# A change to a kernel

A Trainium2 kernel in raw Bass. Each change is traced through the code before it is run; then its result is given, and at the end why.

## The inputs

From the reference program:

~~~python
kernel_name = 'mk_gnn_resnorm_d1_gnn_r8_b42399'
_drawn_inputs = setup_inputs
def setup_inputs(seed: int=0):
    np.random.seed(seed)
    _w = jnp.asarray
    def _rec_inputs():
        import jax
        import jax.numpy as jnp
        _gk = jax.random.key(seed)
        x = -0.000202 + 1 * jax.random.normal(jax.random.fold_in(_gk, 1), (12500, 128), jnp.float32)
        _s = jax.random.randint(jax.random.fold_in(_gk, 2), (200000,), 0, 12500, jnp.int32)
        _d = jax.random.randint(jax.random.fold_in(_gk, 3), (200000,), 0, 12500, jnp.int32)
        _loop = jnp.arange(12500, dtype=jnp.int32)
        src = jnp.concatenate([_s, _d, _loop])
        dst = jnp.concatenate([_d, _s, _loop])
        _o = jnp.argsort(dst, stable=True)
        src = src[_o]
        dst = dst[_o]
        return (x, src, dst)
    x, src, dst = _rec_inputs()
    def _L0_gnn_setup():
        import jax, jax.numpy as jnp
        import numpy as np
        N_NODES = 6250
        N_EDGES = 100000
        IN_FEAT = 128
        OUT_FEAT = 128
        key = jax.random.key(seed)
        ks = jax.random.split(key, 9)
        s = 1.0 / np.sqrt(IN_FEAT)
        return {'x': jax.random.normal(ks[0], (N_NODES, IN_FEAT), dtype=jnp.float32), 'src': jax.random.randint(ks[1], (N_EDGES,), 0, N_NODES), 'dst': jax.random.randint(ks[2], (N_EDGES,), 0, N_NODES), 'W1': jax.random.uniform(ks[3], (IN_FEAT, OUT_FEAT), jnp.float32, -s, s), 'b1': jax.random.uniform(ks[4], (OUT_FEAT,), jnp.float32, -s, s), 'W2': jax.random.uniform(ks[5], (OUT_FEAT, 1), jnp.float32, -s, s), 'b2': jax.random.uniform(ks[6], (1,), jnp.float32, -s, s), 'W4': jax.random.uniform(ks[7], (IN_FEAT, OUT_FEAT), jnp.float32, -s, s), 'b4': jax.random.uniform(ks[8], (OUT_FEAT,), jnp.float32, -s, s)}
    _L0_gnn_all = _L0_gnn_setup()
    _L0_gnn_in = {k: v for k, v in _L0_gnn_all.items() if k in ('W1', 'b1', 'W2', 'b2', 'W4', 'b4')}
    del _L0_gnn_all
    return {'x': x, 'src': src, 'dst': dst, 'L0_gnn_W1': _L0_gnn_in['W1'], 'L0_gnn_b1': _L0_gnn_in['b1'], 'L0_gnn_W2': _L0_gnn_in['W2'], 'L0_gnn_b2': _L0_gnn_in['b2'], 'L0_gnn_W4': _L0_gnn_in['W4'], 'L0_gnn_b4': _L0_gnn_in['b4']}
def setup_inputs(seed=0):
    import zlib
    import numpy as np
    out = dict(_drawn_inputs(seed))
    spreads = {}
    factors = {'L0_gnn_b1': 26.638}
    for name, (base, spread) in spreads.items():
        noise = np.random.default_rng([zlib.crc32(name.encode()), seed]).standard_normal(out[name].shape)
        drawn = base * np.exp(spread * noise) if base else spread * noise
        out[name] = jnp.asarray(drawn.astype(out[name].dtype))
    for name, factor in factors.items():
        out[name] = (out[name] * factor).astype(out[name].dtype)
    return out
~~~

## The kernel

This version passes the check below. Parts that the changes do not touch are left out, as marked.

~~~python
import concourse.bass as bass
from concourse import mybir
from contextlib import ExitStack
FP32 = mybir.dt.float32
BF16 = mybir.dt.bfloat16
I32 = mybir.dt.int32
ALU = mybir.AluOpType
ACT = mybir.ActivationFunctionType
AX = mybir.AxisListType
P = 128
F = 128
EPS = 1e-5
ROUND = 12582912.0
BT = 7
NB = 4
K = BT * NB
CHUNK = K * P
BATCH = BT * P
NEAR = 42
WK = 3 * NEAR
SW = F + 2
RB = 6
SLOTS = 4
DB = 2
HELD = 22
EARLY = 3
PACE = {10: 12, 13: 18, 16: 24}
PAIRS = (BT + 1) // 2
STEPS = 4
GT = 4
COLS = 8
BANKS = 7
STAGES = 4
GU = 4
ZR = 10
class Sizes:
    def __init__(self, nodes, edges):
        self.nodes, self.edges = nodes, edges
        self.chunks = edges // CHUNK
        self.batches = self.chunks * NB
        left = edges - self.chunks * CHUNK
        assert 0 < left <= BATCH
        self.left = left
        self.full_tiles = edges // P
        self.last_rows = edges - self.full_tiles * P
        assert 0 < self.last_rows < P
        self.tiles = self.full_tiles + 1
        self.tail_tiles = self.tiles - self.chunks * K
        self.last_base = nodes - P
        self.gp = max(n for n in range(1, P) if edges % (n * GU) == 0 and nodes % (n * GU) == 0)
        self.edge_turns = edges // (self.gp * GU)
        self.node_tiles = nodes // self.gp
        self.tp = max(n for n in range(1, P + 1) if nodes % (n * GT) == 0)
        self.each = nodes // self.tp
        self.groups = self.each // GT
        self.held = [(h + 1) * self.batches // (HELD + 1) for h in range(HELD)]
        assert min(b - a for a, b in zip([0] + self.held, self.held)) > PAIRS * STEPS and self.groups > 16
class Chain:
    def __init__(self, eng, sem, before):
        self.eng, self.sem, self.count = eng, sem, before
    def __call__(self, ins):
        ins.then_inc(self.sem, 1)
        self.count = self.count + 1
        self.eng.wait_ge(self.sem, self.count)
def wait(eng, sem, value):
    if value > 0:
        eng.wait_ge(sem, value)
def build(nc, x, src, dst, W1, b1, W2, b2, W4, b4, x_cols, x_turned, src_tiles, dst_tiles, firsts, out):
    z = Sizes(x.shape[0], src.shape[0])
    with ExitStack() as ctx:
        def sb(name, shape, dt=FP32):
            return ctx.enter_context(nc.sbuf_tensor(name, shape, dt))
        def ps(name, shape, dt=FP32):
            return ctx.enter_context(nc.psum_tensor(name, shape, dt))
        def sem(name):
            return ctx.enter_context(nc.semaphore(name))
        def sems(name, n):
            return [sem(f"{name}{i}") for i in range(n)]
        acc = nc.dram_tensor("acc", (z.nodes + P, F + 1), FP32, kind="Internal").ap()
        table = nc.dram_tensor("table", (z.nodes, 2 * F), FP32, kind="Internal").ap()
        parts_of = nc.dram_tensor("parts_of", (SLOTS, 3 * P, F), BF16, kind="Internal").ap()
# ... lines 82 to 94 left out
        before = sb("before", [P, P])
# ... lines 96 to 104 left out
        bad = sb("bad", [P, 1])
        arena = sb("arena", [P, RB * BT * 2 * F])
        gath = arena[:, :].rearrange("p (t f) -> p t f", f=2 * F)
        held_x = sb("held_x", [P, HELD * BT, F])
        held_u = sb("held_u", [P, BT, F])
        held_xT = sb("held_xT", [P, 2, P])
# ... lines 111 to 141 left out
        def in_arena(n):
            lo = taken[0]
            taken[0] = lo + n
            assert taken[0] <= RB * BT * 2 * F
            return arena[:, lo:lo + n]
        dst_at = in_arena(z.tiles).bitcast(I32)
        first_i = in_arena(z.batches + 1).bitcast(I32)
# ... lines 149 to 169 left out
        g_rows = in_arena(F + 1)
        g_acc = in_arena(F + 1)
        g_x = in_arena(F)
        g_xT = in_arena(P)
        g_lin = in_arena(F)
        g_mix = in_arena(F)
        ps_z = [ps(f"ps_z{n}", [P, 2 * GT, F]) for n in range(2)]
        ps_sum = ps("ps_sum", [P, 512])
        ps_win = ps("ps_win", [P, 512])
        ps_log = ps("ps_log", [P, 512])
        ps_hid = ps("ps_hid", [P, 512])
        ps_col = ps_win[:, 2 * F:2 * F + P]
        ps_group = [ps_z[0][:, 0:GT, :], ps_z[0][:, GT:2 * GT, :], ps_z[1][:, 0:GT, :], ps_z[1][:, GT:2 * GT, :]] + [
            bank[:, :].rearrange("p (t f) -> p t f", f=F) for bank in (ps_hid, ps_log, ps_sum)]
        ps_rel = [ps_z[n][:, 0:GT, :].rearrange("p t f -> p (t f)") for n in range(2)]
        def ps_wgt(g):
            lo = (g % 2) * BT
            return ps_log[:, lo:lo + tiles_of(g)]
        const_in = sem("const_in")
        w_in = sem("w_in")
        iota_done = sem("iota_done")
        const_chain = sem("const_chain")
        const_done = sem("const_done")
        src_in = sems("src_in", EARLY + 1)
        dst_in = sem("dst_in")
        first_in = sem("first_in")
        base_chain = sem("base_chain")
        base_ready = sem("base_ready")
        rel_ready = sem("rel_ready")
        col_placed = sem("col_placed")
        group_in = sems("group_in", COLS)
        turned = sem("turned")
        turn_copied = sem("turn_copied")
        table_out = sems("table_out", STAGES)
        window_in = sems("window_in", 3)
        win_ready = sem("win_ready")
        own_ready = sem("own_ready")
        win_read = sem("win_read")
        high_ready = sem("high_ready")
        rest_ready = sem("rest_ready")
        mid_ready = sem("mid_ready")
        low_ready = sem("low_ready")
        parts_out = sems("parts_out", 2)
        parts_in = sems("parts_in", 2 * NB)
        rows_of_dst_in = sems("rows_of_dst_in", 2)
        held_in = sem("held_in")
        heldT_ready = sem("heldT_ready")
        heldT_copied = sem("heldT_copied")
        held_u_ready = sem("held_u_ready")
        held_u_copied = sem("held_u_copied")
        x_copied = sem("x_copied")
        gathered = sems("gathered", RB)
        away_ready = sem("away_ready")
        hot_ready = sem("hot_ready")
        z_ready = sem("z_ready")
        z_read = sem("z_read")
        relu_ready = sem("relu_ready")
        logit_ready = sem("logit_ready")
        wgt_ready = sem("wgt_ready")
        wgt_col_ready = sem("wgt_col_ready")
        hot_en_ready = sem("hot_en_ready")
        scaled = sem("scaled")
        summed = sem("summed")
        sums_out = sem("sums_out")
        carry_ready = sem("carry_ready")
        rows_chain = sem("rows_chain")
        rows_done = sem("rows_done")
        norm_chain = sem("norm_chain")
        y_ready = sem("y_ready")
        y_out = sems("y_out", 2)
        judge_chain = sem("judge_chain")
        judged = sem("judged")
        total_ready = sem("total_ready")
        flag_chain = sem("flag_chain")
        flag_ready = sem("flag_ready")
        sp_gate = sem("sp_gate")
        act_gate = sem("act_gate")
        pool_gate = sem("pool_gate")
        dve_gate = sem("dve_gate")
        g_clear = sem("g_clear")
        g_cleared = sem("g_cleared")
        g_tile = sem("g_tile")
        g_ids_in = sems("g_ids_in", GU)
        g_x_in = sems("g_x_in", GU)
        g_added = sems("g_added", GU)
        g_node_in = sems("g_node_in", GU)
        g_node_out = sems("g_node_out", GU)
        (g_theta_ready, g_thetaT_ready, g_thetaT_copied, g_hid_ready, g_relu_ready, g_logit_ready,
         g_wgt_ready, g_terms_ready, g_dst_ready, g_spread, g_same_ready, g_to_ready, g_sum_ready,
         g_rows_ready, g_xT_ready, g_xT_copied, g_lin_ready, g_y_ready, g_chain, gn_chain) = [
            sem(name) for name in (
                "g_theta_ready", "g_thetaT_ready", "g_thetaT_copied", "g_hid_ready", "g_relu_ready",
                "g_logit_ready", "g_wgt_ready", "g_terms_ready", "g_dst_ready", "g_spread",
                "g_same_ready", "g_to_ready", "g_sum_ready", "g_rows_ready", "g_xT_ready",
                "g_xT_copied", "g_lin_ready", "g_y_ready", "g_chain", "gn_chain")]
        last_chunk = z.chunks - 1
        all_batches = z.batches + 1
        first_tiles = RB * BT
        def chunk_of(g):
            return min(g // NB, last_chunk)
        def chunk_and_place(g):
            return chunk_of(g), g - chunk_of(g) * NB
        def end_of(c):
            return all_batches if c == last_chunk else (c + 1) * NB
        def tiles_of(g):
            return z.tail_tiles if g == z.batches else BT
        held_no = {g: h for h, g in enumerate(z.held)}
        ringed = [g for g in range(all_batches) if g not in held_no]
        place = {g: n for n, g in enumerate(ringed)}
        def slot_of(g):
            return (place[g] % RB) * BT
        def landed(g):
            return 16 * (BT * (place[g] // RB) + tiles_of(g))
        def held_step(g):
            for h, at in enumerate(z.held):
                n = g - (z.held[h - 1] + 1 if h else 0)
                if g < at:
                    return (h, n // STEPS, n % STEPS) if 0 <= n < PAIRS * STEPS else None
            return None
        def pair(q):
            return range(2 * q, min(BT, 2 * q + 2))
        def wait_for_table(eng):
            for s in range(STAGES):
                eng.wait_ge(table_out[s], 16 * len(range(s, z.groups, STAGES)))
            eng.wait_ge(x_copied, 16 * z.groups)
        def by_chunk(a, k):
            return a[:, 0:z.chunks * k].rearrange("p (c k) -> p c k", k=k)
        def by_batch(a):
            return a[:, 0:z.chunks * K].rearrange("p (c k) -> p c k", k=BT)
        def spread_over(a, n, k):
            return a[:, 0:n].rearrange("p (c a) -> p c a", a=1).to_broadcast([P, n, k])
        def place_bases(dve):
            v = nc.vector
            link = Chain(dve, base_chain, 0)
            dve.wait_ge(first_in, 16)
            n, c = z.batches, z.chunks
            link(v.tensor_scalar(base_i[:, :], by_chunk(first_i, NB)[:, :, 0], z.last_base, None, ALU.min))
            v.tensor_tensor(by_chunk(near_off, NB), by_chunk(first_i, NB), spread_over(base_i, c, NB), ALU.subtract)
            link(v.tensor_tensor(near_off[:, n:n + 1], first_i[:, n:n + 1], base_i[:, c - 1:c], ALU.subtract))
            link(v.tensor_scalar(near_off[:, :], near_off[:, :], 0.0, float(P - NEAR), ALU.max, ALU.min))
            link(v.tensor_scalar(near_row[:, :], near_off[:, :], 3.0, None, ALU.mult))
            v.tensor_copy(base_f[:, :], base_i[:, :]).then_inc(base_ready, 1)
            dve.wait_ge(base_ready, 1)
            v.tensor_tensor(by_chunk(neg_ids, NB), by_chunk(near_off, NB), spread_over(base_f, c, NB), ALU.add)
            link(v.tensor_tensor(neg_ids[:, n:n + 1], near_off[:, n:n + 1], base_f[:, c - 1:c], ALU.add))
            v.tensor_scalar(neg_ids[:, :], neg_ids[:, :], node_no[:, :], -1.0, ALU.add, ALU.mult).then_inc(base_ready, 1)
            link(v.tensor_tensor(step[:, 1:c], base_f[:, 0:c - 1], base_f[:, 1:c], ALU.subtract))
        def place_rel(dve):
            v = nc.vector
            dve.wait_ge(dst_in, 16)
            lo = z.chunks * K
            v.tensor_tensor(by_chunk(rel, K), by_chunk(dst_at, K), spread_over(base_i, z.chunks, K), ALU.subtract)
            v.tensor_tensor(rel[:, lo:z.tiles], dst_at[:, lo:z.tiles],
                            base_i[:, last_chunk:z.chunks].to_broadcast([P, z.tiles - lo]), ALU.subtract)\
                .then_inc(rel_ready, 1)
            dve.wait_ge(rel_ready, 1)
        def in_table(a, k):
            return a.rearrange("(p i) f -> p i f", i=z.each)[:, k * GT:(k + 1) * GT, :]
        def load_group(sp, k):
            s = k % COLS
            sp.dma_start(group_cols[:, s, :, :], x_turned[:, k * GT:(k + 1) * GT, :]).then_inc(group_in[s], 16)
        def copy_x(sp, k):
            each = z.nodes // z.groups
            sp.dma_start(table[k * each:(k + 1) * each, F:2 * F], x[k * each:(k + 1) * each, :]).then_inc(x_copied, 16)
        def project_group(pe, k):
            s, bank = k % COLS, ps_group[k % BANKS]
            pe.wait_ge(group_in[s], 16 * (k // COLS + 1))
            wait(pe, turn_copied, k - BANKS + 1)
            for t in range(GT):
                last = nc.tensor.matmul(bank[0:z.tp, t, :], group_cols[:, s, t, :], w14[:, 0:F],
                                        start=True, stop=True)
            last.then_inc(turned, 1)
        def copy_group(act, k):
            s = k % STAGES
            act.wait_ge(turned, k + 1)
            wait(act, table_out[s], 16 * (k // STAGES))
            act.sem_inc(act_gate, 1)
            nc.scalar.copy(group_u[0:z.tp, s, :, :], ps_group[k % BANKS][0:z.tp, :, :]).then_inc(turn_copied, 1)
            act.wait_ge(turn_copied, k + 1)
            act.dma_start(in_table(table, k)[:, :, 0:F], group_u[0:z.tp, s, :, :]).then_inc(table_out[s], 16)
        def turn_held(pe, h, q):
            pe.wait_ge(held_in, 16 * BT * HELD)
            wait(pe, held_u_copied, h * PAIRS + q)
            for t, e in enumerate(pair(q)):
                last = nc.tensor.transpose(ps_hid[:, t * P:(t + 1) * P], held_x[:, h * BT + e, :], ident[:, :])
            last.then_inc(heldT_ready, 1)
        def copy_heldT(act, h, q):
            n = len(pair(q))
            act.wait_ge(heldT_ready, h * PAIRS + q + 1)
            wait(act, held_u_ready, h * PAIRS + q)
            nc.scalar.copy(held_xT[:, 0:n, :], ps_hid[:, 0:n * P].rearrange("p (t e) -> p t e", e=P))\
                .then_inc(heldT_copied, 1)
        def project_held(pe, h, q):
            pe.wait_ge(heldT_copied, h * PAIRS + q + 1)
            for t, e in enumerate(pair(q)):
                last = nc.tensor.matmul(ps_hid[:, (2 + t) * P:(3 + t) * P], held_xT[:, t, :], w14[:, 0:F],
                                        start=True, stop=True)
            last.then_inc(held_u_ready, 1)
        def copy_held(act, h, q):
            n = len(pair(q))
            act.wait_ge(held_u_ready, h * PAIRS + q + 1)
            if h:
                act.wait_ge(z_read, z.held[h - 1] + 1)
            nc.scalar.copy(held_u[:, 2 * q:2 * q + n, :],
                           ps_hid[:, 2 * P:(2 + n) * P].rearrange("p (t f) -> p t f", f=F)).then_inc(held_u_copied, 1)
        def load_parts(sp, g):
            buf = g % (2 * NB)
            row = sp.value_load(near_row[0:1, g:g + 1], min_val=0, max_val=3 * (P - NEAR))
            sp.dma_start(parts[0:WK, buf, :], parts_of[chunk_of(g) % SLOTS, bass.ds(row, WK), :])\
                .then_inc(parts_in[buf], 16)
        def store_parts(sp, c):
            sp.wait_ge(low_ready, c + 1)
            sp.sem_inc(sp_gate, 1)
            sp.dma_start(parts_of[c % SLOTS, :, :].rearrange("(p m) f -> p m f", m=3), stage[:, c % 2, :, :])\
                .then_inc(parts_out[c % 2], 16)
            sp.wait_ge(parts_out[c % 2], 16 * (c // 2 + 1))
            sp.sem_inc(sp_gate, 1)
            for g in range(c * NB, end_of(c)):
                load_parts(sp, g)
        def load_window(sp, c):
            base = sp.value_load(base_i[0:1, c:c + 1], min_val=0, max_val=z.last_base)
            sp.dma_start(winT[:, c % 2, :], x_cols[:, bass.ds(base, P)]).then_inc(window_in[c % 3], 16)
            sp.dma_start(window[:, c % 3, :], x[bass.ds(base, P), :]).then_inc(window_in[c % 3], 16)
        def store_result(sp, c):
            sp.wait_ge(y_ready, c + 1)
            if c:
                sp.wait_ge(y_out[(c - 1) % 2], 16 * ((c - 1) // 2 + 1))
            sp.sem_inc(sp_gate, 1)
            base = sp.value_load(base_i[0:1, c:c + 1], min_val=0, max_val=z.last_base)
            sp.dma_start(out[bass.ds(base, P), :], yout[:, c % 2, :]).then_inc(y_out[c % 2], 16)
        def load_src(sp, lo, hi, to):
            sp.dma_start(src_at[:, lo:hi], src_tiles[:, lo:hi]).then_inc(to, 16)
        def windows_sync(sp):
# ... lines 403 to 408 left out
            for k in range(COLS):
                load_group(sp, k)
            for h in range(EARLY + 1):
                lo = z.held[h - 1] * BT + BT if h else 0
                load_src(sp, lo, z.held[h] * BT if h < EARLY else z.tiles, src_in[EARLY])
            for to, what in ((w2[:, :], W2),
                             (b1_rows[:, :], b1.rearrange("(a o) -> a o", a=1).to_broadcast([P, F])),
                             (b4_rows[:, :], b4.rearrange("(a o) -> a o", a=1).to_broadcast([P, F])),
                             (w2_rows[:, :], W2.rearrange("f a -> a f").to_broadcast([P, F])),
                             (b1_col[:, :], b1.rearrange("(p a) -> p a", a=1)),
                             (b2_col[:, :], b2.rearrange("(a o) -> a o", a=1).to_broadcast([P, 1]))):
                sp.dma_start(to, what).then_inc(const_in, 16)
            sp.dma_start(dst_at[:, :], dst_tiles).then_inc(dst_in, 16)
            sp.wait_ge(base_ready, 1)
            sp.sem_inc(sp_gate, 1)
            load_window(sp, 0)
            for k in range(z.groups):
                copy_x(sp, k)
                if k + COLS < z.groups:
                    sp.wait_ge(turned, k + 1)
                    sp.sem_inc(sp_gate, 1)
                    load_group(sp, k + COLS)
            store_parts(sp, 0)
            for c in range(last_chunk + 1):
                if c < last_chunk:
                    wait(sp, rows_done, c - 1)
                    wait(sp, win_ready, c)
                    sp.sem_inc(sp_gate, 1)
                    load_window(sp, c + 1)
                    store_parts(sp, c + 1)
                if c:
                    store_result(sp, c - 1)
            store_result(sp, last_chunk)
            for q in range(2):
                sp.wait_ge(y_out[q], 16 * len(range(q, last_chunk + 1, 2)))
            sp.sem_inc(sp_gate, 1)
        def windows_gpsimd(pool):
            for h, g in enumerate(z.held):
                if h <= EARLY:
                    pool.wait_ge(src_in[h], 16 if h < EARLY else 16 * (EARLY + 1))
                    pool.sem_inc(pool_gate, 1)
                if h in PACE:
                    pool.wait_ge(turned, PACE[h])
                    pool.sem_inc(pool_gate, 1)
                for t in range(BT):
                    ids = bass.IndirectOffsetOnAxis(ap=src_at[:, g * BT + t:g * BT + t + 1], axis=0)
                    nc.gpsimd.indirect_dma_start(held_x[:, h * BT + t, :], None, x, ids).then_inc(held_in, 16)
            wait_for_table(pool)
            pool.wait_ge(judged, 1)
            pool.sem_inc(pool_gate, 1)
            for n, g in enumerate(ringed):
                if n >= RB:
                    pool.wait_ge(scaled, ringed[n - RB] + 1)
                    pool.sem_inc(pool_gate, 1)
                if n >= 3:
                    pool.wait_ge(z_ready, ringed[n - 3] + 1)
                    pool.sem_inc(pool_gate, 1)
                for t in range(tiles_of(g)):
                    ids = bass.IndirectOffsetOnAxis(ap=src_at[:, g * BT + t:g * BT + t + 1], axis=0)
                    nc.gpsimd.indirect_dma_start(gath[:, slot_of(g) + t, :], None, table, ids)\
                        .then_inc(gathered[place[g] % RB], 16)
        def windows_tensor(pe):
            def own_side(g):
                b, buf = g % 2, g % (2 * NB)
                wait(pe, relu_ready, g - 1)
                pe.wait_ge(parts_in[buf], 16 * (g // (2 * NB) + 1))
                pe.wait_ge(hot_ready, g + 1)
                for t in range(tiles_of(g)):
                    last = nc.tensor.matmul(ps_z[b][:, t, :], hot_ne[0:WK, b, t * P:(t + 1) * P],
                                            parts[0:WK, buf, :], start=True, stop=True)
                last.then_inc(z_ready, 1)
            def carry(c):
                pe.wait_ge(carry_ready, c)
                pe.wait_ge(sums_out, c)
                nc.tensor.matmul(ps_sum[:, 0:SW], carry_sel[:, c % 2, :], sums[:, :], start=True, stop=False)
            def add_up(g):
                b = g % 2
                stop = g + 1 == end_of(chunk_of(g))
                pe.wait_ge(hot_en_ready, g + 1)
                pe.wait_ge(scaled, g + 1)
                pe.wait_ge(wgt_col_ready, g + 1)
                for t in range(tiles_of(g)):
                    last = nc.tensor.matmul(ps_sum[:, 0:SW], hot_en[:, b, t, :], scaled_x[:, b, t, :],
                                            start=(g == 0 and t == 0), stop=(stop and t == tiles_of(g) - 1))
                last.then_inc(summed, 1)
            def project_window(c):
                pe.wait_ge(window_in[c % 3], 32 * (c // 3 + 1))
                wait(pe, win_read, c)
                nc.tensor.matmul(ps_win[:, 0:2 * F], winT[:, c % 2, :], w14[:, :], start=True, stop=True)\
                    .then_inc(win_ready, 1)
            pe.wait_ge(w_in, 16 * 2)
            for k in range(z.groups):
                project_group(pe, k)
                if k == z.groups // 2:
                    pe.wait_ge(col_placed, 1)
                    project_window(0)
            pe.wait_ge(turn_copied, z.groups)
            check_tensor(pe)
            own_side(0)
            for g in range(all_batches):
                c, j = chunk_and_place(g)
                if g + 1 < all_batches:
                    own_side(g + 1)
                if j == 0 and c < last_chunk:
                    pe.wait_ge(hot_en_ready, g + 1)
                    project_window(c + 1)
                if j == 0 and c:
                    carry(c)
                add_up(g)
                if held_step(g):
                    h, q, step_no = held_step(g)
                    if step_no == 0:
                        turn_held(pe, h, q)
                    if step_no == 2:
                        project_held(pe, h, q)
        def windows_scalar(act):
            def load_dst_rows(p):
                lo, hi = p * DB * BATCH, min(z.edges, (p + 1) * DB * BATCH)
                nc.scalar.dma_start(dst_rows[0:WK, p % 2, 0:hi - lo],
                                    dst[lo:hi].rearrange("(a e) -> a e", a=1).to_broadcast([WK, hi - lo]))\
                    .then_inc(rows_of_dst_in[p % 2], 16)
            def distance(g):
                b, p, lo = g % 2, g // DB, g % DB * BATCH
                n = tiles_of(g) * P if g < z.batches else z.left
                wait(act, hot_ready, g - 1)
                act.wait_ge(rows_of_dst_in[p % 2], 16 * (p // 2 + 1))
                nc.scalar.activation(away[0:WK, b, 0:n], dst_rows[0:WK, p % 2, lo:lo + n], ACT.Abs,
                                     bias=neg_ids[0:WK, g:g + 1]).then_inc(away_ready, 1)
            def one_hot(g):
                b = g % 2
                n = tiles_of(g) * P if g < z.batches else z.left
                wait(act, z_ready, g - 1)
                act.wait_ge(away_ready, g + 1)
                nc.scalar.activation(hot_ne[0:WK, b, 0:n], away[0:WK, b, 0:n], ACT.Relu, bias=ones_col[0:WK, :],
                                     scale=-1.0).then_inc(hot_ready, 1)
            def gate(g):
                b, n = g % 2, tiles_of(g)
                wait(act, summed, g - 1)
                act.wait_ge(logit_ready, g + 1)
                nc.scalar.activation(ps_wgt(g), logit[:, b, 0:n], ACT.Sigmoid, bias=b2_col[:, :])\
                    .then_inc(wgt_ready, 1)
                nc.scalar.activation(scaled_x[:, b, 0:n, F], logit[:, b, 0:n], ACT.Sigmoid, bias=b2_col[:, :])\
                    .then_inc(wgt_col_ready, 1)
            def high(c):
                act.wait_ge(own_ready, c + 1)
                wait(act, parts_out[c % 2], 16 * (c // 2))
                nc.scalar.copy(stage[:, c % 2, 0, :], own[:, :]).then_inc(high_ready, 1)
            def mid(c):
                act.wait_ge(rest_ready, c + 1)
                nc.scalar.copy(stage[:, c % 2, 1, :], rest[:, :]).then_inc(mid_ready, 1)
# ... lines 559 to 565 left out
                    mid(0)
            act.wait_ge(const_in, 16 * 6)
            act.wait_ge(base_ready, 2)
            for g in range(2):
                distance(g)
                one_hot(g)
            load_dst_rows(2)
            for g in range(all_batches):
                c, j = chunk_and_place(g)
                if j == 2 and c < last_chunk:
                    mid(c + 1)
                gate(g)
                if j == 1 and c < last_chunk:
                    high(c + 1)
                if g + 2 < all_batches:
                    distance(g + 2)
                    one_hot(g + 2)
                if g % DB == DB - 1 and (g + 3) // DB * DB + DB < all_batches:
                    load_dst_rows((g + 3) // DB + 1)
                if held_step(g):
                    h, q, step_no = held_step(g)
                    if step_no == 1:
                        copy_heldT(act, h, q)
                    if step_no == 3:
                        copy_held(act, h, q)
        def inverse_root(link):
            v = nc.vector
            link(v.tensor_scalar(var[:, :], mv[:, 1:2], EPS, None, ALU.add))
            v.tensor_scalar(neg_half[:, :], var[:, :], -0.5, None, ALU.mult)
            link(v.tensor_scalar(bits[:, :], var[:, :].bitcast(I32), 1, None, ALU.logical_shift_right))
            link(v.tensor_scalar(rstd[:, :].bitcast(I32), bits[:, :], -1.0, float(0x5F3759DF), ALU.mult, ALU.add))
            for _ in range(3):
                link(v.scalar_tensor_tensor(square[:, :], rstd[:, :], rstd[:, :], neg_half[:, :],
                                            ALU.mult, ALU.mult))
                link(v.scalar_tensor_tensor(rstd[:, :], square[:, :], 1.5, rstd[:, :], ALU.add, ALU.mult))
        ROWS, NORM = 4, 9
        def windows_vector(dve):
            v = nc.vector
            def difference(g):
                b, n = g % 2, tiles_of(g)
                dve.wait_ge(z_ready, g + 1)
                if g in held_no:
                    dve.wait_ge(held_u_copied, (held_no[g] + 1) * PAIRS)
                    u = held_u[:, 0:n, :]
                else:
                    dve.wait_ge(gathered[place[g] % RB], landed(g))
                    u = gath[:, slot_of(g):slot_of(g) + n, 0:F]
                v.tensor_tensor(ps_z[b][:, 0:n, :], ps_z[b][:, 0:n, :], u, ALU.subtract).then_inc(z_read, 1)
                dve.wait_ge(z_read, g + 1)
            def weigh(g):
                b, n = g % 2, tiles_of(g)
                wait(dve, logit_ready, g)
                v.scalar_tensor_tensor(diff[:, 0:n, :], ps_z[b][:, 0:n, :], 0.0,
                                       w2_rows[:, :].rearrange("p (a f) -> p a f", a=1).to_broadcast([P, n, F]),
                                       ALU.max, ALU.mult).then_inc(relu_ready, 1)
            def add_logit(g):
                b, n = g % 2, tiles_of(g)
                wait(dve, wgt_col_ready, g - 1)
                dve.wait_ge(relu_ready, g + 1)
                v.tensor_reduce(logit[:, b, 0:n], diff[:, 0:n, :], AX.X, ALU.add).then_inc(logit_ready, 1)
            def one_hot_rows(g):
                b, n, lo = g % 2, tiles_of(g), g * BT
                wait(dve, summed, g - 1)
                v.tensor_tensor(hot_en[:, b, 0:n, :],
                                ps_col.rearrange("p (a n) -> p a n", a=1).to_broadcast([P, n, P]),
                                rel[:, lo:lo + n].rearrange("p (t a) -> p t a", a=1).to_broadcast([P, n, P]),
                                ALU.is_equal).then_inc(hot_en_ready, 1)
            def scale_rows(g):
                b, n = g % 2, tiles_of(g)
                rows = held_x[:, held_no[g] * BT:held_no[g] * BT + n, :] if g in held_no else \
                    gath[:, slot_of(g):slot_of(g) + n, F:2 * F]
                dve.wait_ge(wgt_ready, g + 1)
                v.tensor_tensor(scaled_x[:, b, 0:n, 0:F], rows,
                                ps_wgt(g).rearrange("p (t a) -> p t a", a=1).to_broadcast([P, n, F]), ALU.mult)\
                    .then_inc(scaled, 1)
            def take_sums(c):
                dve.wait_ge(summed, end_of(c))
                v.tensor_copy(sums[:, :], ps_sum[:, 0:SW]).then_inc(sums_out, 1)
            def take_window(c):
                dve.wait_ge(win_ready, c + 1)
                wait(dve, low_ready, c)
                v.tensor_tensor(own[:, :], ps_win[:, 0:F], b1_rows[:, :], ALU.add).then_inc(own_ready, 1)
                wait(dve, rows_done, c - 2)
                v.tensor_tensor(lin[:, c % 3, :], ps_win[:, F:2 * F], b4_rows[:, :], ALU.add).then_inc(win_read, 1)
            def take_high(c):
                dve.wait_ge(high_ready, c + 1)
                v.tensor_tensor(rest[:, :], own[:, :], stage[:, c % 2, 0, :], ALU.subtract).then_inc(rest_ready, 1)
            def low(c):
                dve.wait_ge(mid_ready, c + 1)
                v.tensor_tensor(stage[:, c % 2, 2, :], rest[:, :], stage[:, c % 2, 1, :], ALU.subtract)\
                    .then_inc(low_ready, 1)
            def select_carry(c):
                v.tensor_scalar(carry_sel[:, c % 2, :], col_minus_row[:, :], step[:, c:c + 1], None,
                                ALU.is_equal).then_inc(carry_ready, 1)
            def finish_rows(c):
                link = Chain(dve, rows_chain, c * ROWS)
                dve.wait_ge(sums_out, c + 1)
                dve.wait_ge(win_read, c + 1)
                link(v.tensor_scalar(sw1[:, :], sums[:, F:F + 1], 1.0, None, ALU.add))
                link(v.scalar_tensor_tensor(mix[:, :], window[:, c % 3, :], sw1[:, :],
                                            sums[:, 0:F], ALU.mult, ALU.subtract))
# ... lines 667 to 669 left out
                link(v.bn_stats(stats[:, :], y[:, :]))
                dve.sem_inc(dve_gate, 1)
                link(v.bn_aggr(mv[:, :], stats[:, :]))
            def normalise(c):
                link = Chain(dve, norm_chain, c * NORM)
                inverse_root(link)
                dve.sem_inc(dve_gate, 1)
                wait(dve, y_out[c % 2], 16 * (c // 2))
                v.scalar_tensor_tensor(yout[:, c % 2, :], y[:, :], mv[:, 0:1], rstd[:, :].to_broadcast([P, F]),
                                       ALU.subtract, ALU.mult).then_inc(y_ready, 1)
            def judge(piece):
# ... lines 681 to 699 left out
                if piece == 3:
                    for w, (e, most) in enumerate(((0, P - 1.0), (2, P - 1.0), (3, NEAR - 1.0), (5, NEAR - 1.0), (6, 0.0))):
                        v.tensor_scalar(wrong[:, w:w + 1], extremes[:, e:e + 1], most, None, ALU.is_gt)
                    for w, (e, least) in enumerate(((1, 0.0), (2, 0.0), (4, 0.0), (5, 0.0), (7, -float(P)))):
                        v.tensor_scalar(wrong[:, 5 + w:6 + w], extremes[:, e:e + 1], least, None, ALU.is_lt)
                    v.tensor_scalar(wrong[:, 10:11], base_f[:, 0:1], 0.0, None, ALU.not_equal)
                    link(v.tensor_scalar(wrong[:, 11:12], base_f[:, last_chunk:z.chunks], float(z.last_base), None,
                                         ALU.not_equal))
                    v.tensor_reduce(bad[:, :], wrong[:, :], AX.X, ALU.add).then_inc(judged, 1)
# ... lines 709 to 742 left out
        JUDGE = (0, 2, 3, 4)
        def constants_gpsimd(pool):
            nc.gpsimd.iota(col_minus_row[:, :], [[1, P]], base=0, channel_multiplier=-1,
                           allow_small_or_imprecise_dtypes=True).then_inc(iota_done, 1)
            nc.gpsimd.iota(row_no[:, :], [[0, 1]], base=0, channel_multiplier=1,
                           allow_small_or_imprecise_dtypes=True).then_inc(iota_done, 1)
        def constants_vector(dve):
            v = nc.vector
            dve.wait_ge(iota_done, 2)
            link = Chain(dve, const_chain, 0)
            v.tensor_scalar(ident[:, :], col_minus_row[:, :], 0.0, None, ALU.is_equal)
            v.tensor_scalar(before[:, :], col_minus_row[:, :], 0.0, None, ALU.is_lt)
            v.tensor_scalar(ps_col, col_minus_row[:, :], row_no[:, :], None, ALU.add).then_inc(col_placed, 1)
            link(v.tensor_scalar(part_no[:, :], row_no[:, :], 1.0, 1.0 / 3.0, ALU.subtract, ALU.mult))
            link(v.tensor_scalar(node_no[:, :], part_no[:, :], ROUND, None, ALU.add))
            link(v.tensor_scalar(node_no[:, :], node_no[:, :], ROUND, None, ALU.subtract))
            v.memset(ones_col[:, :], 1.0)
            v.memset(scaled_x[:, :, :, F + 1:SW], 1.0)
            v.memset(hot_ne[:, :, :], 0.0)
            v.tensor_scalar(spare_row[:, :], row_no[:, :], float(z.nodes), None, ALU.add).then_inc(const_done, 1)
            dve.wait_ge(const_done, 1)
        def check_tensor(pe):
            pe.wait_ge(judged, 1)
            nc.tensor.matmul(ps_log[0:1, 0:1], bad[:, :], ones_col[:, :], start=True, stop=True)\
                .then_inc(total_ready, 1)
        def check_vector(dve):
            link = Chain(dve, flag_chain, 0)
            dve.wait_ge(total_ready, 1)
            link(nc.vector.tensor_scalar(flag_f[0:1, :], ps_log[0:1, 0:1], 1.0, None, ALU.min))
            nc.vector.tensor_copy(flag[0:1, :], flag_f[0:1, :]).then_inc(flag_ready, 1)
        G, tiles = z.gp, z.edge_turns * GU
        def edge_tiles(eng, tile):
            with eng.Fori(0, z.edge_turns) as i:
                for u in range(GU):
                    tile(i * GU + u, i, u)
        def node_tiles(eng, tile):
            with eng.Fori(0, z.node_tiles // GU) as i:
                for u in range(GU):
                    tile(i * GU + u, i, u)
        def general_sync(sp):
# ... lines 783 to 790 left out
            sp.wait_ge(g_cleared, 16 * (per // ZR + 1))
            sp.sem_inc(g_tile, 1)
            def edge(t, i, u):
                sp.wait_ge(g_tile, t + 1)
                sp.dma_start(g_src[0:G, :], src[bass.ds(t * G, G)].rearrange("(p a) -> p a", a=1))\
                    .then_inc(g_ids_in[u], 16)
                sp.dma_start(g_dst[0:G, :], dst[bass.ds(t * G, G)].rearrange("(p a) -> p a", a=1))\
                    .then_inc(g_ids_in[u], 16)
            def node(n, i, u):
                sp.dma_start(g_acc[0:G, :], acc[bass.ds(n * G, G), :]).then_inc(g_node_in[u], 16)
                sp.dma_start(g_x[0:G, :], x[bass.ds(n * G, G), :]).then_inc(g_node_in[u], 16)
                sp.wait_ge(g_y_ready, n + 1)
                sp.dma_start(out[bass.ds(n * G, G), :], yout[0:G, 0, :]).then_inc(g_node_out[u], 16)
                sp.wait_ge(g_node_out[u], 16 * (i + 1))
                sp.sem_inc(sp_gate, 1)
            edge_tiles(sp, edge)
            sp.wait_ge(g_tile, tiles + 1)
            node_tiles(sp, node)
        def general_gpsimd(pool):
            def edge(t, i, u):
                pool.wait_ge(g_ids_in[u], 32 * (i + 1))
                pool.sem_inc(pool_gate, 1)
                for to, ids in ((g_xs, g_src), (g_xd, g_dst)):
                    nc.gpsimd.indirect_dma_start(to[0:G, :], None, x,
                                                 bass.IndirectOffsetOnAxis(ap=ids[0:G, :], axis=0))\
                        .then_inc(g_x_in[u], 16)
                pool.wait_ge(g_rows_ready, t + 1)
                pool.sem_inc(pool_gate, 1)
                nc.gpsimd.indirect_dma_start(acc, bass.IndirectOffsetOnAxis(ap=g_to[0:G, :], axis=0),
                                             g_rows[0:G, :], None, compute_op=ALU.add)\
                    .then_inc(g_added[u], 16)
                pool.wait_ge(g_added[u], 16 * (i + 1))
                pool.sem_inc(g_tile, 1)
            edge_tiles(pool, edge)
        def general_tensor(pe):
            def edge(t, i, u):
# ... lines 827 to 842 left out
            def node(n, i, u):
                pe.wait_ge(g_node_in[u], 32 * (i + 1))
                nc.tensor.transpose(ps_rel[1][:, 0:G], g_x[0:G, :], ident[0:G, 0:G]).then_inc(g_xT_ready, 1)
                pe.wait_ge(g_xT_copied, n + 1)
                nc.tensor.matmul(ps_win[0:G, 0:F], g_xT[:, 0:G], w14[:, F:2 * F], start=True, stop=True)\
                    .then_inc(g_lin_ready, 1)
# ... lines 849 to 851 left out
            def edge(t, i, u):
                act.wait_ge(g_thetaT_ready, t + 1)
                nc.scalar.copy(g_thetaT[:, 0:G], ps_rel[1][:, 0:G]).then_inc(g_thetaT_copied, 1)
                act.wait_ge(g_hid_ready, t + 1)
                nc.scalar.activation(g_hidden[:, 0:G], ps_hid[:, 0:G], ACT.Relu, bias=b1_col[:, :])\
                    .then_inc(g_relu_ready, 1)
                act.wait_ge(g_logit_ready, t + 1)
                nc.scalar.activation(g_wgt[0:G, :], ps_log[0:G, 0:1], ACT.Sigmoid, bias=b2_col[0:G, :])\
                    .then_inc(g_wgt_ready, 1)
            def node(n, i, u):
                act.wait_ge(g_xT_ready, n + 1)
                nc.scalar.copy(g_xT[:, 0:G], ps_rel[1][:, 0:G]).then_inc(g_xT_copied, 1)
            edge_tiles(act, edge)
            node_tiles(act, node)
        def general_vector(dve):
            EDGE, NODE = 4, 14
# ... lines 868 to 871 left out
            def edge(t, i, u):
# ... lines 873 to 878 left out
                dve.wait_ge(g_spread, t + 1)
                v.tensor_scalar(g_same[0:G, 0:G], ps_rel[0][0:G, 0:G], g_dst_f[0:G, :], None, ALU.is_equal)\
                    .then_inc(g_same_ready, 1)
                dve.wait_ge(g_same_ready, t + 1)
# ... lines 883 to 889 left out
                dve.wait_ge(g_wgt_ready, t + 1)
                v.tensor_scalar(g_terms[0:G, 0:F], g_theta[0:G, :], g_wgt[0:G, :], None, ALU.mult)\
                    .then_inc(g_terms_ready, 1)
                dve.wait_ge(g_to_ready, t + 1)
                dve.wait_ge(g_sum_ready, t + 1)
                v.tensor_copy(g_rows[0:G, :], ps_sum[0:G, 0:F + 1]).then_inc(g_rows_ready, 1)
            def node(n, i, u):
# ... lines 897 to 903 left out
                link(v.bn_stats(stats[0:G, :], y[0:G, :]))
                dve.sem_inc(dve_gate, 1)
                link(v.bn_aggr(mv[0:G, :], stats[0:G, :]))
                inverse_root(link)
# ... lines 908 to 910 left out
            node_tiles(dve, node)
        def unless_placed(eng, general):
            eng.wait_ge(flag_ready, 1)
            asked = eng.value_load(flag[0:1, :], min_val=0, max_val=1)
            with eng.If(asked > 0):
                general(eng)
        block = ctx.enter_context(nc.Block())
        @block.sync
        def _(sp):
            windows_sync(sp)
            unless_placed(sp, general_sync)
        @block.gpsimd
        def _(pool):
            constants_gpsimd(pool)
            windows_gpsimd(pool)
            unless_placed(pool, general_gpsimd)
        @block.tensor
        def _(pe):
            pe.wait_ge(const_done, 1)
            windows_tensor(pe)
            unless_placed(pe, general_tensor)
        @block.scalar
        def _(act):
            act.wait_ge(const_done, 1)
            windows_scalar(act)
            unless_placed(act, general_scalar)
        @block.vector
        def _(dve):
            constants_vector(dve)
            windows_vector(dve)
            unless_placed(dve, general_vector)
_INS = ["x", "src", "dst", "L0_gnn_W1", "L0_gnn_b1", "L0_gnn_W2", "L0_gnn_b2", "L0_gnn_W4", "L0_gnn_b4"]
def lay_out(inputs):
# ... lines 944 to 953 left out
    arrays["in_firsts"] = _np.ascontiguousarray(dst[0::BATCH])
    return arrays
def kernel(**inputs):
    import concourse.bacc as _bacc
    from concourse import mybir as _mybir
    from concourse.bass_utils import run_bass_kernel_spmd as _run
    nc = _bacc.Bacc("TRN2", target_bir_lowering=False, num_devices=1)
    arrays = lay_out(inputs)
    args = [nc.dram_tensor(name, a.shape, _mybir.dt.from_np(a.dtype), kind="ExternalInput").ap()
            for name, a in arrays.items()]
    out = nc.dram_tensor("out", arrays["in_x"].shape, _mybir.dt.float32, kind="ExternalOutput").ap()
    build(nc, *args, out)
    r = _run(nc, [arrays], core_ids=[0])
    return r.results[0]["out"]
~~~

## The check

Each version is built for the chip and then run in the instruction-level simulator with its race detector on. The run must end, and the outputs must be finite and agree with the reference within bounds. A version can fail by a data race, a semaphore race, a deadlock, NaN or inf, wrong values, a read of memory that it has not written, or a refusal by the build. The simulator fills memory that was never written with NaN and refuses most reads of bytes that still belong to an earlier tile.

## Change 1, to the kernel above

~~~diff
--- before.py
+++ after.py
@@ -19,6 +19,7 @@
 NEAR = 42
 WK = 3 * NEAR
 SW = F + 2
+AHEAD = 3
 RB = 6
 SLOTS = 4
 DB = 2
@@ -212,13 +213,13 @@
         parts_out = sems("parts_out", 2)
         parts_in = sems("parts_in", 2 * NB)
         rows_of_dst_in = sems("rows_of_dst_in", 2)
-        held_in = sem("held_in")
+        held_in = sems("held_in", AHEAD)
         heldT_ready = sem("heldT_ready")
         heldT_copied = sem("heldT_copied")
         held_u_ready = sem("held_u_ready")
         held_u_copied = sem("held_u_copied")
         x_copied = sem("x_copied")
-        gathered = sems("gathered", RB)
+        gathered = sems("gathered", AHEAD)
         away_ready = sem("away_ready")
         hot_ready = sem("hot_ready")
         z_ready = sem("z_ready")
@@ -278,8 +279,12 @@
         place = {g: n for n, g in enumerate(ringed)}
         def slot_of(g):
             return (place[g] % RB) * BT
-        def landed(g):
-            return 16 * (BT * (place[g] // RB) + tiles_of(g))
+        def first_of(g):
+            return place[g] * BT
+        def wait_landed(eng, g):
+            end = first_of(g) + tiles_of(g)
+            for m in range(end - AHEAD, end):
+                eng.wait_ge(gathered[m % AHEAD], 16 * (m // AHEAD + 1))
         def held_step(g):
             for h, at in enumerate(z.held):
                 n = g - (z.held[h - 1] + 1 if h else 0)
@@ -348,7 +353,8 @@
             act.wait_ge(turn_copied, k + 1)
             act.dma_start(in_table(table, k)[:, :, 0:F], group_u[0:z.tp, s, :, :]).then_inc(table_out[s], 16)
         def turn_held(pe, h, q):
-            pe.wait_ge(held_in, 16 * BT * HELD)
+            for m in range(HELD * BT - AHEAD, HELD * BT):
+                pe.wait_ge(held_in[m % AHEAD], 16 * (m // AHEAD + 1))
             wait(pe, held_u_copied, h * PAIRS + q)
             for t, e in enumerate(pair(q)):
                 last = nc.tensor.transpose(ps_hid[:, t * P:(t + 1) * P], held_x[:, h * BT + e, :], ident[:, :])
@@ -451,8 +457,12 @@
                     pool.wait_ge(turned, PACE[h])
                     pool.sem_inc(pool_gate, 1)
                 for t in range(BT):
+                    m = h * BT + t
+                    if m >= AHEAD:
+                        pool.wait_ge(held_in[m % AHEAD], 16 * (m // AHEAD))
+                        pool.sem_inc(pool_gate, 1)
                     ids = bass.IndirectOffsetOnAxis(ap=src_at[:, g * BT + t:g * BT + t + 1], axis=0)
-                    nc.gpsimd.indirect_dma_start(held_x[:, h * BT + t, :], None, x, ids).then_inc(held_in, 16)
+                    nc.gpsimd.indirect_dma_start(held_x[:, m, :], None, x, ids).then_inc(held_in[m % AHEAD], 16)
             wait_for_table(pool)
             pool.wait_ge(judged, 1)
             pool.sem_inc(pool_gate, 1)
@@ -460,13 +470,14 @@
                 if n >= RB:
                     pool.wait_ge(scaled, ringed[n - RB] + 1)
                     pool.sem_inc(pool_gate, 1)
-                if n >= 3:
-                    pool.wait_ge(z_ready, ringed[n - 3] + 1)
-                    pool.sem_inc(pool_gate, 1)
                 for t in range(tiles_of(g)):
+                    m = first_of(g) + t
+                    if m >= AHEAD:
+                        pool.wait_ge(gathered[m % AHEAD], 16 * (m // AHEAD))
+                        pool.sem_inc(pool_gate, 1)
                     ids = bass.IndirectOffsetOnAxis(ap=src_at[:, g * BT + t:g * BT + t + 1], axis=0)
                     nc.gpsimd.indirect_dma_start(gath[:, slot_of(g) + t, :], None, table, ids)\
-                        .then_inc(gathered[place[g] % RB], 16)
+                        .then_inc(gathered[m % AHEAD], 16)
         def windows_tensor(pe):
             def own_side(g):
                 b, buf = g % 2, g % (2 * NB)
@@ -608,7 +619,7 @@
                     dve.wait_ge(held_u_copied, (held_no[g] + 1) * PAIRS)
                     u = held_u[:, 0:n, :]
                 else:
-                    dve.wait_ge(gathered[place[g] % RB], landed(g))
+                    wait_landed(dve, g)
                     u = gath[:, slot_of(g):slot_of(g) + n, 0:F]
                 v.tensor_tensor(ps_z[b][:, 0:n, :], ps_z[b][:, 0:n, :], u, ALU.subtract).then_inc(z_read, 1)
                 dve.wait_ge(z_read, g + 1)
~~~

### Trace

1. The diff, hunk by hunk.
 - `AHEAD = 3` is added.
 - `held_in` becomes three semaphores, and `gathered` goes from `RB` = 6 to three.
 - `landed` is replaced by `first_of` and `wait_landed`.
 - `turn_held` (TensorE) waits on three semaphores instead of one total.
 - The held gathers get a wait per tile from m = 3 and increment `held_in[m % AHEAD]`. The destination `held_x[:, m, :]` is the same address.
 - The ring gathers lose the `z_ready` wait, gain a wait per tile, and increment `gathered[m % AHEAD]`.
 - `difference` (VectorE) calls `wait_landed`.

2. Sizes. With 12500 nodes and 412500 edges, `CHUNK` is 3584. That gives 115 chunks, 460 full batches and `left` = 340. There are 3223 tiles, so `tail_tiles` = 3. `held` is 20, 40, ..., 440, which is 22 batches. `ringed` has 461 - 22 = 439 entries, and batch 460 has place 438. Semaphore objects change by +2 and -3, so the total falls by one.

3. Is `first_of(g) = place[g] * BT` a contiguous numbering in issue order? Every ringed batch but the last has seven tiles, and the short one is batch 460 at place 438, the end of the list. So m runs 0 to 438*7+2 = 3068 with no gaps, in the order in which the pool loop issues. A short batch in the middle would break the count, and there is none.

4. Held gathers, by hand. For m = 0, 1, 2 there is no wait. For m = 3 the wait is `held_in[0] >= 16`, which is m = 0 landed. For m = 77 (h = 11, t = 0) it is `held_in[2] >= 16*25`; the earlier members of that class are 2, 5, ..., 74, which is 25 of them. For m = 153 it is `held_in[0] >= 16*51`, with members 0 to 150. Each wait demands everything issued so far on that semaphore, so at most one DMA is in flight per semaphore.

5. Can two different increments meet one of these waits? The Trainium skill's DMA page warns that two in-flight DMAs sharing a semaphore let partial completions fill a count early, because each DMA posts up to sixteen separate increments. Here DMA m+3 is issued only after the full count through m, so no partial count of m+3 can stand in for m. The `wait_ge` followed by `sem_inc(pool_gate, 1)` sits before each issue on the Pool queue, in the form used at the other Pool waits. That closes the mixing.

6. `turn_held`: m = 151, 152, 153. The waits are `held_in[1] >= 16*51`, `held_in[2] >= 16*51` and `held_in[0] >= 16*52`. Class 1 has members 1 to 151 (51), class 2 has 2 to 152 (51), and class 0 has 0 to 153 (52). Each is the exact final total, 154 tiles in all, so the wait covers every held row and can be met. VectorE reads `held_x` in `scale_rows` with no wait of its own. `difference` of the same batch waits for `held_u_copied >= (held_no + 1) * PAIRS`, which follows `project_held`, `copy_heldT` and `turn_held`, and so those three waits.

7. Ring gathers and `wait_landed`. For place 0, end = 7 and m = 4, 5, 6: `gathered[1] >= 32`, `gathered[2] >= 32`, `gathered[0] >= 48`. Members up to 6 are 1 and 4; 2 and 5; 0, 3 and 6. All seven tiles are covered. For place 200, end = 1407 and m = 1404, 1405, 1406: each wait is 16*469, and each class has 469 members by then. For the tail, m = 3066, 3067, 3068: each is 16*1023 = 16368, which is the final total. Three consecutive m always hit the three residues. Earlier tiles in each class are implied by the count.

8. Could a later gather pass a `wait_landed` threshold early? Tile m+3 on that semaphore is issued after `gathered[m % AHEAD] >= 16 * ((m+3) // 3)`, which equals 16*(m//3+1), the same threshold. So the level is reached by tile m alone. The larger count, 16368 against about 8300 before, is still modest.

9. Does dropping `z_ready` uncover a slot overwrite? For n >= 6 the wait `scaled >= ringed[n - RB] + 1` remains. `scale_rows` is the last reader of that slot's x half. `difference` reads the u half and is followed by `dve.wait_ge(z_read, g + 1)` on the same VectorE queue. Thus n = 6 waits for batch 0's `scaled`, and n = 438 for that of `ringed[432]`. Both halves are finished before the overwrite.

10. The first fill of slots 3 to 5 formerly waited for batches 0 to 2, and now does not. Those slots share `arena` with `dst_at`, `first_i` and the general path's buffers. The gate before the loop is still `wait_for_table(pool)` and `judged >= 1`. `dst_at` and `first_i` fill columns 0 to 3683, inside slots 0 to 2 (columns below 5376), whose first fill never had the `z_ready` gate. The printed `g_` buffers are used only under the `If` after `flag_ready`. The allocations in lines 149 to 169 are left out, so an early reader there cannot be named; no printed line shows one.

11. Can the new waits deadlock? Pool waits only for DMAs it has already issued, plus the unchanged `turned`, `scaled` and `judged`. `scaled` of batch g needs gathers up to g, issued at least six ring places before the wait on it. Held batches need only the held gathers, all issued before the ring loop. Removing `z_ready` takes an edge away, so no cycle is formed.

12. Legality. The gather operands keep their form, each with one index per partition, and `pool_gate` gains only local increments. The names `first_of`, `wait_landed` and `AHEAD` are defined before use, and no printed line still calls `landed`.

13. Weighing. Every new threshold equals the count of its own issued members, and reuse of slots keeps `scaled`. The riskiest new access is VectorE's read of `gath` after only three waits, closed by `gathered[m % AHEAD]` being waited before each reissue. The unseen arena residents leave a small doubt. The forecast is that the version passes, with fewer gathers in flight.

Verdict before the run: it passes the check (chance of passing: 90 in 100).

### Result

The version passed the check.

## Why change 1 passed

A near version failed with a semaphore race:

~~~text
SemaphoreRace: Pool (I-12299) waits for semaphore $151 held_in >= 16, which can be met by Pool (I-12291) (incremented it to 16) and also by Pool (I-12297) (incremented it to 48): on hardware the wait may pass after either.
~~~

From that version to this one (the hunks that bear on the fault; one other is left out):

~~~diff
--- before.py
+++ after.py
@@ -214,5 +214,5 @@
         parts_in = sems("parts_in", 2 * NB)
         rows_of_dst_in = sems("rows_of_dst_in", 2)
-        held_in = sem("held_in")
+        held_in = sems("held_in", AHEAD)
         heldT_ready = sem("heldT_ready")
         heldT_copied = sem("heldT_copied")
@@ -220,5 +220,5 @@
         held_u_copied = sem("held_u_copied")
         x_copied = sem("x_copied")
-        gathered = sems("gathered", RB)
+        gathered = sems("gathered", AHEAD)
         away_ready = sem("away_ready")
         hot_ready = sem("hot_ready")
@@ -280,9 +280,10 @@
         def slot_of(g):
             return (place[g] % RB) * BT
-        def landed(g):
-            return 16 * (BT * (place[g] // RB) + tiles_of(g))
-        ring_gathers = [(g, t) for g in ringed for t in range(tiles_of(g))]
-        def landed_so_far(g, t):
-            return 16 * (BT * (place[g] // RB) + t + 1)
+        def first_of(g):
+            return place[g] * BT
+        def wait_landed(eng, g):
+            end = first_of(g) + tiles_of(g)
+            for m in range(end - AHEAD, end):
+                eng.wait_ge(gathered[m % AHEAD], 16 * (m // AHEAD + 1))
         def held_step(g):
             for h, at in enumerate(z.held):
@@ -353,5 +354,6 @@
             act.dma_start(in_table(table, k)[:, :, 0:F], group_u[0:z.tp, s, :, :]).then_inc(table_out[s], 16)
         def turn_held(pe, h, q):
-            pe.wait_ge(held_in, 16 * BT * HELD)
+            for m in range(HELD * BT - AHEAD, HELD * BT):
+                pe.wait_ge(held_in[m % AHEAD], 16 * (m // AHEAD + 1))
             wait(pe, held_u_copied, h * PAIRS + q)
             for t, e in enumerate(pair(q)):
@@ -456,9 +458,10 @@
                     pool.sem_inc(pool_gate, 1)
                 for t in range(BT):
-                    if h * BT + t >= AHEAD:
-                        pool.wait_ge(held_in, 16 * (h * BT + t - AHEAD + 1))
+                    m = h * BT + t
+                    if m >= AHEAD:
+                        pool.wait_ge(held_in[m % AHEAD], 16 * (m // AHEAD))
                         pool.sem_inc(pool_gate, 1)
                     ids = bass.IndirectOffsetOnAxis(ap=src_at[:, g * BT + t:g * BT + t + 1], axis=0)
-                    nc.gpsimd.indirect_dma_start(held_x[:, h * BT + t, :], None, x, ids).then_inc(held_in, 16)
+                    nc.gpsimd.indirect_dma_start(held_x[:, m, :], None, x, ids).then_inc(held_in[m % AHEAD], 16)
             wait_for_table(pool)
             pool.wait_ge(judged, 1)
@@ -469,11 +472,11 @@
                     pool.sem_inc(pool_gate, 1)
                 for t in range(tiles_of(g)):
-                    if n * BT + t >= AHEAD:
-                        g_in, t_in = ring_gathers[n * BT + t - AHEAD]
-                        pool.wait_ge(gathered[place[g_in] % RB], landed_so_far(g_in, t_in))
+                    m = first_of(g) + t
+                    if m >= AHEAD:
+                        pool.wait_ge(gathered[m % AHEAD], 16 * (m // AHEAD))
                         pool.sem_inc(pool_gate, 1)
                     ids = bass.IndirectOffsetOnAxis(ap=src_at[:, g * BT + t:g * BT + t + 1], axis=0)
                     nc.gpsimd.indirect_dma_start(gath[:, slot_of(g) + t, :], None, table, ids)\
-                        .then_inc(gathered[place[g] % RB], 16)
+                        .then_inc(gathered[m % AHEAD], 16)
         def windows_tensor(pe):
             def own_side(g):
~~~

The place most likely to break was the wait per gather inside `windows_gpsimd`, because it asks about one particular DMA while later ones are in flight. The near version kept one `held_in` and waited for `16 * (h * BT + t - AHEAD + 1)`. At m = 3 that is 16, while gathers 0, 1 and 2 are all in flight and add up to 48. The message names this wait, `held_in >= 16`, as one that can be met by the increment to 16 and also by the one to 48.

The rule is in the message. The Trainium skill's DMA page gives the mechanism: a DMA's engines post their increments separately, so two DMAs in flight on one semaphore can fill each other's count, and one semaphore per slot in flight avoids that.

`held_in = sems("held_in", AHEAD)` with `held_in[m % AHEAD]` keeps it right. Gather m waits for `16 * (m // AHEAD)`, everything issued on that semaphore so far, so only one DMA is in flight on it. `gathered` is treated alike. In the near version, all the gathers of one batch shared a `gathered` semaphore, with up to three of them in flight at once, so the same fault is likely there; that version's run shows only the first message.

The kernel before the change let many gathers share `held_in`, protected because its only wait asked for the full total, `16 * BT * HELD`.

On a chip. No chip run of this version is shown, and a pass in the simulator leaves that open.

The trace in hindsight. The forecast was right. Steps 4, 5 and 8 decided it: each reissue waits for the whole count already issued on its semaphore, so no partial count of a later gather can stand in for an earlier one. The finals recount: 52, 51 and 51 held gathers, and 1023 ring gathers per semaphore.

One figure is false. Step 8 says "about 8300 before"; the old largest count was 16 * (7 * 73 + 3) = 8224. Nothing rests on it. Step 11's list of Pool's waits is also short: in `windows_gpsimd`, besides its own DMAs, `turned`, `scaled` and `judged`, Pool waits on `src_in`, `table_out` and `x_copied`, whose DMAs other queues issue. Those waits are unchanged, so the conclusion stands.

Step 10 rested on left-out lines for the other readers of `arena`. The run reported no race over the earlier fill of slots 3 to 5, which settles that doubt for the simulator only.

To carry over. When a change adds waits on individual DMAs to a stream that used to wait only for totals, check that every increment of its semaphore that a wait does not count is ordered after that wait or after the increments that it counts. Otherwise give each DMA in flight its own semaphore.
